# A change to a kernel

A Trainium2 kernel in raw Bass. Each change is traced through the code before it is run; then its result is given, and at the end why.

## The inputs

From the reference program:

~~~python
kernel_name = 'mk_recurrent_d1_jaxref_r4_177763'
_drawn_inputs = setup_inputs
def setup_inputs(seed: int=0):
    np.random.seed(seed)
    _w = jnp.asarray
    def _L0_attn_setup():
        import jax, jax.numpy as jnp
        import numpy as np
        D_INNER = 512
        D_STATE = 16
        DT_RANK = 128
        BATCH = 2
        SEQLEN = 512
        key = jax.random.key(seed)
        ks = jax.random.split(key, 5)
        x = jax.random.normal(ks[0], (BATCH, SEQLEN, D_INNER), dtype=jnp.float32)
        x_proj_w = jax.random.normal(ks[1], (DT_RANK + 2 * D_STATE, D_INNER), dtype=jnp.float32) * (1.0 / np.sqrt(D_INNER))
        dt_proj_w = jax.random.normal(ks[2], (D_INNER, DT_RANK), dtype=jnp.float32) * (1.0 / np.sqrt(DT_RANK))
        dt_proj_b = jax.random.normal(ks[3], (D_INNER,), dtype=jnp.float32) * 0.1
        a_init = jnp.broadcast_to(jnp.arange(1, D_STATE + 1, dtype=jnp.float32)[None, :], (D_INNER, D_STATE))
        A_log = jnp.log(a_init)
        D_param = jnp.ones((D_INNER,), dtype=jnp.float32)
        return {'x': x, 'x_proj_w': x_proj_w, 'dt_proj_w': dt_proj_w, 'dt_proj_b': dt_proj_b, 'A_log': A_log, 'D_param': D_param}
    _L0_attn_in = _L0_attn_setup()
    def _L0_ffn_setup():
        import jax, jax.numpy as jnp
        import numpy as np
        N, S, D = (8, 512, 512)
        O = 512
        E = 8
        K = 2
        key = jax.random.key(seed)
        ks = jax.random.split(key, 5)
        scale_in = 1.0 / np.sqrt(D)
        x = jax.random.normal(ks[0], (N, S, D), dtype=jnp.float32)
        gate_w = jax.random.uniform(ks[1], (D, E), dtype=jnp.float32, minval=-scale_in, maxval=scale_in)
        gate_b = jax.random.uniform(ks[2], (E,), dtype=jnp.float32, minval=-scale_in, maxval=scale_in)
        expert_w = jax.random.uniform(ks[3], (E, D, O), dtype=jnp.float32, minval=-scale_in, maxval=scale_in)
        expert_b = jax.random.uniform(ks[4], (E, O), dtype=jnp.float32, minval=-scale_in, maxval=scale_in)
        return {'x': x, 'gate_w': gate_w, 'gate_b': gate_b, 'expert_w': expert_w, 'expert_b': expert_b}
    _L0_ffn_in = _L0_ffn_setup()
    _d = {'L0_attn_x': _L0_attn_in['x'], 'L0_attn_x_proj_w': _L0_attn_in['x_proj_w'], 'L0_attn_dt_proj_w': _L0_attn_in['dt_proj_w'], 'L0_attn_dt_proj_b': _L0_attn_in['dt_proj_b'], 'L0_attn_A_log': _L0_attn_in['A_log'], 'L0_attn_D_param': _L0_attn_in['D_param'], 'L0_ffn_gate_w': _L0_ffn_in['gate_w'], 'L0_ffn_gate_b': _L0_ffn_in['gate_b'], 'L0_ffn_expert_w': _L0_ffn_in['expert_w'], 'L0_ffn_expert_b': _L0_ffn_in['expert_b']}
    _x0 = _d['L0_attn_x']
    _d['L0_attn_x'] = jax.random.normal(jax.random.fold_in(jax.random.key(seed), 1), (16, 512, 512), dtype=_x0.dtype)
    del _x0
    return _d
def setup_inputs(seed=0):
    import zlib
    import numpy as np
    out = dict(_drawn_inputs(seed))
    spreads = {'L0_attn_D_param': (1.0, 0.2)}
    factors = {}
    for name, (base, spread) in spreads.items():
        noise = np.random.default_rng([zlib.crc32(name.encode()), seed]).standard_normal(out[name].shape)
        drawn = base * np.exp(spread * noise) if base else spread * noise
        out[name] = jnp.asarray(drawn.astype(out[name].dtype))
    for name, factor in factors.items():
        out[name] = (out[name] * factor).astype(out[name].dtype)
    return out
~~~

## The kernel

This version passes the check below. Parts that the changes do not touch are left out, as marked.

~~~python
from contextlib import ExitStack
import concourse.bass as bass
from concourse import mybir
ALU = mybir.AluOpType
ACT = mybir.ActivationFunctionType
AXIS = mybir.AxisListType
F32 = mybir.dt.float32
F32R = mybir.dt.float32r
U32 = mybir.dt.uint32
P = 128
LN_EPS = 1e-5
DA_BANKS = 3
D_SLOTS = 4
QUAD = 4
STEPS = {2: "Z1", 12: "Z2", 21: "NT0", 23: "NT1", 25: "NT2", 27: "NT3", 29: "NX0", 31: "NX1", 33: "Z3",
         42: "NR", 43: "NS", 45: "NK", 49: "NZ0"}
LEAD_STEPS = ["NT0", "NT1", "NT2", "NT3", "NX0", "NX1", "NR", "NS", "NZ0", "NK"]
ORDER = list(STEPS.values())
COPY_LAG = 6
DELTA_LAG = 10
DVE_LAG = 6
GATE_AT = 37
RANK_AT = 48
XD_AT = 11
XD_ADD_AT = 1
POOL_C = (2, 2, 1, 1, 1, 1, 1, 2, 2, 2, 2, 2, 2, 1, 1, 1)
TILES = 15
TILE_AT = {8 + (i * 36) // 10: i for i in range(TILES)}
TURN_LEAD = 4
EVAC_LAG = 1
RELU_LAG = 7
SIG_AT = (29, 32, 45, 48)
OUT_AT = (28, 31, 44, 47)
FIRST_AT = {3: (0, 1), 4: (2, 3)}
SECOND_AT = {5: (0, 1), 6: (2, 3)}
SCATTER_AT = {13: (0, 1), 14: (2, 3, 4), 15: (5, 6, 7)}
def build(nc, x, xw, dw, db, alog, dpar, gw, gb, ew, eb, out):
    B, T, D = x.shape
    R = dw.shape[0]
    N = alog.shape[2]
    E = gw.shape[1]
    DT, TT = D // P, T // P
    UNITS = DT * N
    NQ = N // QUAD
    QUADS = DT * NQ
    PROJ = R + 2 * N + E
    BLK = 2 * TT
    WRING = 3
    CONST = 5 + TILES + E
    CONST_P = CONST + E + 4
    ND = [QUAD - c for c in POOL_C]
    DVE_C = sum(ND)
    ctx = ExitStack()
    with ctx:
        def sb(name, shape, dt=F32):
            return ctx.enter_context(nc.sbuf_tensor(name, shape, dt))
        def psum(name, shape):
            return ctx.enter_context(nc.psum_tensor(name, shape, F32))
        def sem(name):
            return ctx.enter_context(nc.semaphore(name))
        bc_dram = nc.dram_tensor("bc_rows", (B, 2 * N * T), F32, kind="Internal").ap()
        xs_dram = [nc.dram_tensor(f"xs_rows{i}", (TILES * P, D), F32, kind="Internal").ap() for i in range(2)]
        ys_dram = [nc.dram_tensor(f"ys_rows{i}", (TILES * P, D), F32, kind="Internal").ap() for i in range(2)]
# ... lines 64 to 122 left out
        row_u = sb("row_u", [P, 2, BLK], U32)
        xs = sb("xs", [P, 2, D])
        xsT = sb("xsT", [P, 2, DT, P])
        r_sb = sb("r_sb", [P, 2, D])
# ... lines 127 to 135 left out
        xs_in = [sem("xs_in0"), sem("xs_in1")]
        ys_out = [sem("ys_out0"), sem("ys_out1")]
        bc_out = sem("bc_out")
        out_st = [sem(f"out_st{tt}") for tt in range(TT)]
        zero_st = sem("zero_st")
        sorted_st = sem("sorted_st")
        acc_in = [sem(f"acc_in{tt}") for tt in range(TT)]
# ... lines 143 to 165 left out
        row_sum = sem("row_sum")
        rows_ready = sem("rows_ready")
# ... lines 168 to 177 left out
        xt_done = sem("xt_done")
        xst_ready = sem("xst_ready")
        z_done = sem("z_done")
        r_ready = sem("r_ready")
# ... lines 182 to 184 left out
        out_sum = sem("out_sum")
        def from_start(count):
            return max(count, 0) if isinstance(count, int) else count
        def is_last(b):
            return isinstance(b, int) and b == B - 1
        def is_first(b):
            return isinstance(b, int) and b == 0
        def step_no(b, name):
            if b is None:
                return LEAD_STEPS.index(name)
            order = [s for s in ORDER if s[0] != "N"] if is_last(b) else ORDER
            return b * len(ORDER) + (len(LEAD_STEPS) + order.index(name))
        def next_step(b, name):
            return step_no(None, name) if is_first(b) else step_no(b - 1, name)
        def delta_step(b, dt):
            return next_step(b, "NZ0") if dt == 0 else step_no(b, f"Z{dt}")
        def back(j, ring):
            return ring if j >= ring else j + UNITS - max(i for i in range(UNITS) if i % ring == j)
        def on_dve(j):
            return j % QUAD < ND[j // QUAD]
        def dve_no(b, j):
            return b * DVE_C + (sum(ND[:j // QUAD]) + j % QUAD)
        def quad_no(b, q):
            return b * QUADS + q
        def tile_no(b, i):
            return b * TILES + i
        def in_ring(pair, par, i):
            return pair * TILES + (par * TILES + i) // 2
        block = ctx.enter_context(nc.Block())
        def over_batches(eng, body):
            body(0, 0, 0)
            body(1, 1, 0)
            with eng.Fori(1, B // 2 - 1) as i:
                body(i * 2, 0, i)
                body(i * 2 + 1, 1, i)
            body(B - 2, 0, B // 2 - 1)
            body(B - 1, 1, B // 2 - 1)
        @block.sync
        def _(sp):
            def load_x(b):
                if b > 0:
                    sp.wait_ge(proj_done, next_step(b - 1, "NT3") + 1)
                    sp.wait_ge(sorted_st, b * BLK * 16)
                sp.dma_start(xn[:], x[b].rearrange("(t p) d -> p t d", p=P)).then_inc(x_in, 16)
            def zero_rows(i):
                for t in range(0, TILES, TT):
                    n = min(TT, TILES - t)
                    sp.dma_start(xs_dram[i][t * P:(t + n) * P, :].rearrange("(t p) d -> p t d", p=P),
                                 acc[:, 0:n, :]).then_inc(zero_st, 16)
            def send_bc(b):
                sp.wait_ge(proj_used, next_step(b, "NS") + 1)
                sp.dma_start(bc_dram[bass.ds(b, 1), :].rearrange("a (r t) -> (a r) t", t=T),
                             bc_row[:]).then_inc(bc_out, 16)
            def load_bc(b, q, which):
                dst, s, base = (b_sb, b_in, 0) if which == "b" else (c_sb, c_in, N * T)
                src = bc_dram[bass.ds(b, 1), base + q * QUAD * T:base + (q + 1) * QUAD * T]
                src = src.rearrange("a f -> (a f)").partition_broadcast(P)
                sp.dma_start(dst[:, q * QUAD:(q + 1) * QUAD, :].rearrange("p n t -> p (n t)"),
                             src).then_inc(s[q], 16)
            def next_b(b, q):
                sp.wait_ge(dbx_ready, quad_no(b, QUADS - NQ + q) + 1)
                load_bc(b + 1, q, "b")
            def next_c(b, q):
                sp.wait_ge(pp_ready, quad_no(b, QUADS - NQ + q) + 1)
                load_bc(b + 1, q, "c")
            def load_w(b, i):
                g = tile_no(b, i)
                sp.wait_ge(tiles_ready, b + 1)
                sp.wait_ge(z_done, from_start(g - WRING + 1))
                e = sp.value_load(expert_u[0:1, b % 2, i:i + 1], min_val=0, max_val=E - 1)
                sp.dma_start(w_sb[:, i % WRING], ew[bass.ds(e, 1)].rearrange("a (c k) o -> k (a c) o", k=P)
                             ).then_inc(w_in[i % WRING], 16)
            def load_rows(b, i):
                g = tile_no(b, i)
                sp.wait_ge(sorted_st, (b + 1) * BLK * 16)
                sp.wait_ge(xt_done, from_start(g - 1))
                sp.dma_start(xs[:, g % 2], xs_dram[b % 2][i * P:(i + 1) * P, :]).then_inc(xs_in[g % 2], 16)
            def store_rows(b, i):
                g = tile_no(b, i)
                sp.wait_ge(r_ready, g + 1)
                for tt in range(TT):
                    sp.wait_ge(acc_in[tt], from_start((b - 1) * 32))
                sp.dma_start(ys_dram[b % 2][i * P:(i + 1) * P, :], r_sb[:, g % 2]).then_inc(ys_out[g % 2], 16)
            def load_xo(b, tt):
                sp.wait_ge(out_sum, from_start(b * TT + tt - 1))
                sp.dma_start(xo[:, tt % 2], x[b, tt * P:(tt + 1) * P, :]).then_inc(xo_in[tt % 2], 16)
            def store_out(b, tt):
                sp.wait_ge(out_sum, b * TT + tt + 1)
                sp.dma_start(out[b, tt * P:(tt + 1) * P, :], acc[:, tt]).then_inc(out_st[tt], 16)
            load_x(0)
            for dst, src in ((xwg_sb[:, :, 0:R + 2 * N], xw.rearrange("(c k) r -> k c r", k=P)), (dw_sb[:], dw),
                             (db_sb[:], db), (a_sb[:], alog), (dpar_sb[:], dpar),
                             (xwg_sb[:, :, R + 2 * N:], gw.rearrange("(c k) e -> k c e", k=P)),
                             (gb_sb[:], gb.rearrange("a e -> (a e)").partition_broadcast(P)),
                             (s_sb[0:E, 0, 0, :], eb), (s_sb[32:32 + E, 0, 0, :], eb)):
                sp.dma_start(dst, src).then_inc(w_const, 16)
            sp.wait_ge(acc_zero, 1)
            zero_rows(0)
            send_bc(0)
            sp.wait_ge(bc_out, 16)
            for q in range(NQ):
                load_bc(0, q, "b")
                load_bc(0, q, "c")
            zero_rows(1)
            for b in range(B):
                nxt = b < B - 1
                for i in range(TILES):
                    if i < 4 and b > 0:
                        store_rows(b - 1, TILES - 4 + i)
                    if i >= 4:
                        store_rows(b, i - 4)
                    load_w(b, i)
                    load_rows(b, i)
                    if b > 0 and i < NQ - 1:
                        next_c(b - 1, i + 1)
                    if i == 0 and nxt:
                        load_x(b + 1)
                    if i == 13 and nxt:
                        send_bc(b + 1)
                        sp.wait_ge(bc_out, (b + 2) * 16)
                        next_b(b, 0)
                    if i == 14 and nxt:
                        next_b(b, 1)
                        next_b(b, 2)
                        next_b(b, 3)
                        next_c(b, 0)
                    if b > 0:
                        if i == 4:
                            load_xo(b - 1, 0)
                            load_xo(b - 1, 1)
                        if i == 9:
                            store_out(b - 1, 0)
                            load_xo(b - 1, 2)
                        if i == 10:
                            store_out(b - 1, 1)
                            load_xo(b - 1, 3)
                        if i == 13:
                            store_out(b - 1, 2)
                        if i == 14:
                            store_out(b - 1, 3)
            for i in range(TILES - 4, TILES):
                store_rows(B - 1, i)
            for tt in range(TT):
                load_xo(B - 1, tt)
                if tt >= 1:
                    store_out(B - 1, tt - 1)
            store_out(B - 1, TT - 1)
            for tt in range(TT):
                sp.wait_ge(out_st[tt], B * 16)
        @block.gpsimd
        def _(pool):
# ... lines 336 to 345 left out
            for e in range(E):
                nc.gpsimd.memset(seg[:, e * BLK:e * BLK + 1], 0.0).then_inc(const_p, 1)
            nc.gpsimd.affine_select(out=ident[:], in_=ident[:], compare_op=ALU.not_equal, fill=1.0,
                                    base=0, pattern=[[-1, P]], channel_multiplier=1).then_inc(const_p, 1)
# ... lines 350 to 356 left out
            def dbx_quad(b, j):
                dt, q = j // NQ, j % NQ
                if q == 0:
                    pool.wait_ge(u_ready, b * DT + dt + 1)
                if dt == 0:
                    pool.wait_ge(b_in[q], (b + 1) * 16)
                pool.wait_ge(scanned, from_start((quad_no(b, j) - 1) * QUAD))
                nc.gpsimd.tensor_tensor(dbx[:, j % 2], b_sb[:, q * QUAD:(q + 1) * QUAD, :],
                                        u_sb[:, dt % 2, :].unsqueeze(1).to_broadcast([P, QUAD, T]),
                                        ALU.mult).then_inc(dbx_ready, 1)
            def times_c_quad(b, q):
                no = quad_no(b, q)
                if q < NQ:
                    pool.wait_ge(c_in[q], (b + 1) * 16)
                pool.wait_ge(scanned, (no + 1) * QUAD)
                pool.wait_ge(p_ready, dve_no(b, q * QUAD + ND[q] - 1) + 1)
                pool.wait_ge(pp_used, from_start(no - 1))
                n = (q % NQ) * QUAD + ND[q]
                nc.gpsimd.tensor_tensor(pp_sb[:, q % 2, 0:POOL_C[q]], h_sb[:, q % 2, 0:POOL_C[q]],
                                        c_sb[:, n:n + POOL_C[q], :], ALU.mult).then_inc(pp_ready, 1)
            def scatter(b, par, blks):
                if 0 in blks:
                    pool.wait_ge(rows_ready, b + 1)
                    pool.wait_ge(xn_ready, (b + 1) * TT)
                    pool.wait_ge(xt_done, from_start((b - 1) * TILES))
                    pool.wait_ge(zero_st, 2 * 4 * 16)
                    nc.gpsimd.tensor_tensor(pool_pad[:, 0:1], ones[:, 0:1], ones[:, 0:1], ALU.mult)
                for blk in blks:
                    nc.gpsimd.indirect_dma_start(
                        xs_dram[par], bass.IndirectOffsetOnAxis(ap=row_u[:, par, blk:blk + 1], axis=0),
                        xn[:, blk % TT, :], None).then_inc(sorted_st, 16)
            def gather_first(b, par, pair, tts):
                if 0 in tts:
                    pool.wait_ge(ys_out[0], in_ring(pair, par, TILES + 1) * 16)
                    pool.wait_ge(ys_out[1], in_ring(pair, par, TILES) * 16)
                for tt in tts:
                    pool.wait_ge(out_st[tt], b * 16)
                nc.gpsimd.tensor_tensor(pool_pad[:, 1 + tts[0] // 2:2 + tts[0] // 2], ones[:, 0:1], ones[:, 0:1], ALU.mult)
                for tt in tts:
                    nc.gpsimd.indirect_dma_start(
                        acc[:, tt, :], None, ys_dram[par],
                        bass.IndirectOffsetOnAxis(ap=row_u[:, par, tt:tt + 1], axis=0)).then_inc(acc_in[tt], 16)
            def gather_second(b, par, tts):
                for tt in tts:
                    pool.wait_ge(acc_in[tt], b * 32 + 16)
                nc.gpsimd.tensor_tensor(pool_pad[:, 3 + tts[0] // 2:4 + tts[0] // 2], ones[:, 0:1], ones[:, 0:1], ALU.mult)
                for tt in tts:
                    nc.gpsimd.indirect_dma_start(
                        acc[:, tt, :], None, ys_dram[par],
                        bass.IndirectOffsetOnAxis(ap=row_u[:, par, TT + tt:TT + tt + 1], axis=0),
                        compute_op=ALU.add).then_inc(acc_in[tt], 16)
            def batch(b, par, pair):
                before = pair if par else pair - 1
                for j in range(QUADS):
                    dbx_quad(b, j)
                    if is_first(b) and j == 1:
                        scatter(0, 0, range(BLK))
                    if j >= 2:
                        times_c_quad(b, j - 2)
                    elif not is_first(b):
                        times_c_quad(b - 1, j - 2 + QUADS)
                    if not is_first(b):
                        if j in FIRST_AT:
                            gather_first(b - 1, 1 - par, before, FIRST_AT[j])
                        if j in SECOND_AT:
                            gather_second(b - 1, 1 - par, SECOND_AT[j])
                    if not is_last(b) and j in SCATTER_AT:
                        scatter(b + 1, 1 - par, SCATTER_AT[j])
# ... lines 425 to 430 left out
        def _(act):
            def ln_root(b):
                act.wait_ge(bn_done, b * 8 + 3)
                nc.scalar.activation(rstd[:], vpe[:], ACT.Ln).then_inc(ln_act, 1)
                act.wait_ge(ln_act, b * 2 + 1)
                nc.scalar.activation(rstd[:], rstd[:], ACT.Exp, scale=-0.5).then_inc(ln_act, 1)
            def ln_apply(b, tt):
                act.wait_ge(bn_done, (b + 1) * 8)
                nc.scalar.activation(xn[:, tt, :], xn[:, tt, :], ACT.Identity, scale=rstd[:, tt:tt + 1],
                                     bias=shift[:, tt:tt + 1]).then_inc(xn_ready, 1)
            def copy_t(b, par, dt, no):
                act.wait_ge(proj_done, no + 1)
                if dt == 0:
                    act.wait_ge(u_ready, from_start((b - 1) * DT))
                    act.wait_ge(xd_ready, from_start((b - 1) * DT))
                nc.scalar.activation(xT[:, par, dt, :], proj_ps[:], ACT.Copy).then_inc(proj_used, 1)
            def copy_tok(b, pair, no):
                act.wait_ge(proj_done, no + 1)
                act.wait_ge(hot_ready, b)
                nc.scalar.activation(tok[:, 2 * pair:2 * pair + 2, :],
                                     proj_ps[:, 0:2 * PROJ].rearrange("p (t r) -> p t r", r=PROJ),
                                     ACT.Copy).then_inc(proj_used, 1)
            def copy_dun(no):
                act.wait_ge(proj_done, no + 1)
                nc.scalar.activation(dun[:], proj_ps[:], ACT.Copy).then_inc(proj_used, 1)
            def copy_bc(b, no):
                act.wait_ge(proj_done, no + 1)
                act.wait_ge(bc_out, b * 16)
                nc.scalar.activation(bc_row[:], proj_ps[0:2 * N, :], ACT.Copy).then_inc(proj_used, 1)
            def softplus(b, dt, no):
                k = b * DT + dt
                act.wait_ge(proj_done, no + 1)
                act.wait_ge(dbx_ready, from_start((k - 1) * NQ))
                bias = db_sb[:, dt:dt + 1]
                exp_part = u_sb[:, dt % 2, :]
                nc.scalar.activation(exp_part, proj_ps[:], ACT.Abs, bias=bias).then_inc(sp_step, 1)
                nc.scalar.activation(proj_ps[:], proj_ps[:], ACT.Relu, bias=bias).then_inc(sp_max, 1)
                act.wait_ge(sp_step, k * 2 + 1)
                nc.scalar.activation(exp_part, exp_part, ACT.Exp, scale=-1.0).then_inc(sp_step, 1)
                act.wait_ge(sp_step, k * 2 + 2)
                nc.scalar.activation(exp_part, exp_part, ACT.Ln, bias=1.0).then_inc(sp_ready, 1)
            def keep_delta(b, dt):
                act.wait_ge(u_ready, b * DT + dt + 1)
                nc.scalar.activation(delta[:, dt % 2, :], proj_ps[:], ACT.Copy).then_inc(proj_used, 1)
            def times_d(b, par, dt):
                act.wait_ge(proj_used, next_step(b, f"NT{dt}") + 1)
                act.wait_ge(xd_used, b * DT + dt)
                nc.scalar.activation(xD[:], xT[:, par, dt, :], ACT.Copy,
                                     scale=dpar_sb[:, dt:dt + 1]).then_inc(xd_ready, 1)
            def da_unit(b, j):
                dt, n = j // N, j % N
                u = b * UNITS + j
                if n == 0:
                    act.wait_ge(proj_used, delta_step(b, dt) + 1)
                r = back(j, DA_BANKS)
                before, of = (j - r, b) if j >= r else (j - r + UNITS, b - 1)
                if on_dve(before):
                    act.wait_ge(p_ready, from_start(dve_no(of, before) + 1))
                else:
                    act.wait_ge(scanned, from_start(u - r + 1))
                nc.scalar.activation(scan_ps[:, j % DA_BANKS, :], delta[:, dt % 2, :], ACT.Exp,
                                     scale=a_sb[:, dt, n:n + 1]).then_inc(da_ready, 1)
            def copy_y(b, par, dt):
                k = b * DT + dt
                act.wait_ge(p_used, dve_no(b, dt * N + N - QUAD + ND[dt * NQ + NQ - 1] - 1) + 1)
                act.wait_ge(pp_used, (k + 1) * NQ)
                act.wait_ge(out_sum, from_start((b - 1) * TT))
                nc.scalar.activation(s_sb[:, par, :, dt * P:(dt + 1) * P], y_ps[:, dt % 2],
                                     ACT.Copy).then_inc(y_used, 1)
            def keep_turned(b, par, i):
                g = tile_no(b, i)
                act.wait_ge(xt_done, g + 1)
                act.wait_ge(z_done, from_start(g - 1))
                nc.scalar.activation(xsT[:, (par * TILES + i) % 2], xt_ps[:], ACT.Copy).then_inc(xst_ready, 1)
            def tile_relu(b, par, pair, i):
                slot = (par * TILES + i) % 2
                act.wait_ge(z_done, tile_no(b, i) + 1)
                act.wait_ge(ys_out[slot], in_ring(pair, par, i) * 16)
                nc.scalar.activation(r_sb[:, slot], z_ps[:], ACT.Relu, scale=0.5).then_inc(r_ready, 1)
            def sigmoid(b, tt, copied):
                act.wait_ge(y_used, copied)
                c = b * TT * 2 + tt * 2
                z = y_ps[:, tt // 2].rearrange("p t q -> p (t q)")
                act.wait_ge(acc_in[tt], (b + 1) * 32)
                act.wait_ge(out_sum, from_start(b * TT + tt))
                nc.scalar.activation(z, acc[:, tt], ACT.Exp, scale=-1.0).then_inc(sig_step, 1)
                act.wait_ge(sig_step, c + 1)
                nc.scalar.activation(z, z, ACT.Ln, bias=1.0).then_inc(sig_step, 1)
                act.wait_ge(sig_step, c + 2)
                nc.scalar.activation(z, z, ACT.Exp, scale=-1.0).then_inc(sig_ready, 1)
# ... lines 521 to 528 left out
            for dt in range(DT):
                copy_t(0, 0, dt, step_no(None, f"NT{dt}"))
            for pair in range(2):
                copy_tok(0, pair, step_no(None, f"NX{pair}"))
            copy_dun(step_no(None, "NR"))
            copy_bc(0, step_no(None, "NS"))
            softplus(0, 0, step_no(None, "NZ0"))
            keep_delta(0, 0)
            act.wait_ge(a_ready, 1)
            def batch(b, par, pair):
                nxt = not is_last(b)
                for j in range(UNITS):
                    if j == 14 and nxt:
                        ln_root(b + 1)
                    if j in (18, 19) and nxt:
                        ln_apply(b + 1, 2 * (j - 18))
                        ln_apply(b + 1, 2 * (j - 18) + 1)
                    name = STEPS.get(j - COPY_LAG)
                    if name and (nxt or name[0] != "N"):
                        no = step_no(b, name)
                        if name[:2] == "NT":
                            copy_t(b + 1, 1 - par, int(name[2]), no)
                        elif name[:2] == "NX":
                            copy_tok(b + 1, int(name[2]), no)
                        elif name == "NR":
                            copy_dun(no)
                        elif name == "NS":
                            copy_bc(b + 1, no)
                        elif name == "NZ0":
                            softplus(b + 1, 0, no)
                        elif name[0] == "Z":
                            softplus(b, int(name[1]), no)
                    name = STEPS.get(j - DELTA_LAG)
                    if name == "NZ0" and nxt:
                        keep_delta(b + 1, 0)
                    elif name and name[0] == "Z":
                        keep_delta(b, int(name[1]))
                    if j == 0:
                        times_d(b, par, 0)
                    if j % N == XD_AT and j // N < DT - 1:
                        times_d(b, par, j // N + 1)
                    if j - EVAC_LAG in TILE_AT:
                        keep_turned(b, par, TILE_AT[j - EVAC_LAG])
                    if j - RELU_LAG in TILE_AT:
                        tile_relu(b, par, pair, TILE_AT[j - RELU_LAG])
                    if j - RELU_LAG + UNITS in TILE_AT and not is_first(b):
                        tile_relu(b - 1, 1 - par, pair if par else pair - 1, TILE_AT[j - RELU_LAG + UNITS])
                    if j % N == 12:
                        if j >= N:
                            copy_y(b, par, j // N - 1)
                        elif not is_first(b):
                            copy_y(b - 1, 1 - par, DT - 1)
                    if j in SIG_AT and not is_first(b):
                        sigmoid(b - 1, SIG_AT.index(j), b * DT + SIG_AT.index(j) // 2 + 1)
                    da_unit(b, j)
            over_batches(act, batch)
            for j in range(RELU_LAG):
                if j - RELU_LAG + UNITS in TILE_AT:
                    tile_relu(B - 1, 1, B // 2 - 1, TILE_AT[j - RELU_LAG + UNITS])
            copy_y(B - 1, 1, DT - 1)
            for tt in range(TT):
                sigmoid(B - 1, tt, B * DT)
        @block.vector
        def _(dve):
            def ln_stats(b, tt):
                dve.wait_ge(x_in, (b + 1) * 16)
                nc.vector.bn_stats(stats[:, tt, :], xn[:, tt, :]).then_inc(bn_done if tt == TT - 1 else bn_part, 1)
            def ln_var(b):
                dve.wait_ge(bn_part, (b + 1) * (TT - 1))
                dve.wait_ge(bn_done, b * 8 + 1)
                nc.vector.memset(pad[:], 0.0)
                for tt in range(TT):
                    last = nc.vector.bn_aggr(mv[:, tt, :], stats[:, tt, :])
                last.then_inc(bn_done, 1)
                dve.wait_ge(bn_done, b * 8 + 2)
                nc.vector.tensor_scalar(vpe[:], mv[:, :, 1], LN_EPS, None, ALU.add).then_inc(bn_done, 1)
            def ln_newton(b):
                dve.wait_ge(ln_act, b * 2 + 2)
                c = b * 8 + 3
                nc.vector.tensor_tensor(newt[:], rstd[:], rstd[:], ALU.mult).then_inc(bn_done, 1)
                dve.wait_ge(bn_done, c + 1)
                nc.vector.tensor_tensor(newt[:], newt[:], vpe[:], ALU.mult).then_inc(bn_done, 1)
                dve.wait_ge(bn_done, c + 2)
                nc.vector.tensor_scalar(newt[:], newt[:], -0.5, 1.5, ALU.mult, ALU.add).then_inc(bn_done, 1)
                dve.wait_ge(bn_done, c + 3)
                nc.vector.tensor_tensor(rstd[:], rstd[:], newt[:], ALU.mult).then_inc(bn_done, 1)
                dve.wait_ge(bn_done, c + 4)
                nc.vector.scalar_tensor_tensor(shift[:], mv[:, :, 0], -1.0, rstd[:], ALU.mult,
                                               ALU.mult).then_inc(bn_done, 1)
            def delta_u(b, par, dt):
                k = b * DT + dt
                dve.wait_ge(sp_ready, k + 1)
                dve.wait_ge(sp_max, k + 1)
                nc.vector.tensor_tensor(proj_ps[:], proj_ps[:], u_sb[:, dt % 2, :], ALU.add).then_inc(d_sum, 1)
                dve.wait_ge(d_sum, k + 1)
                dve.wait_ge(proj_used, next_step(b, f"NT{dt}") + 1)
                nc.vector.tensor_tensor(u_sb[:, dt % 2, :], proj_ps[:], xT[:, par, dt, :],
                                        ALU.mult).then_inc(u_ready, 1)
            GATE_CHAIN = 5
            def gate(b):
                dve.wait_ge(proj_used, next_step(b, "NX1") + 1)
                c = b * GATE_CHAIN
                nc.vector.tensor_tensor(logit[:], tok[:, :, R + 2 * N:],
                                        gb_sb[:].unsqueeze(1).to_broadcast([P, TT, E]), ALU.add).then_inc(gate_step, 1)
                dve.wait_ge(gate_step, c + 1)
                nc.vector.memset(pad[:], 0.0)
                for tt in range(TT):
                    last = nc.vector.max(top[:, tt, :], logit[:, tt, :])
                last.then_inc(gate_step, 1)
                dve.wait_ge(gate_step, c + 2)
                nc.vector.memset(pad[:], 0.0)
                for tt in range(TT):
                    last = nc.vector.max_index(topi[:, tt, :], top[:, tt, :], logit[:, tt, :])
                last.then_inc(gate_step, 1)
                dve.wait_ge(gate_step, c + 3)
                nc.vector.tensor_copy(topf[:], topi[:]).then_inc(gate_step, 1)
                dve.wait_ge(gate_step, c + 4)
                nc.vector.tensor_tensor(hot[:, :, 0:TT], iota[:, 0:E].unsqueeze(2).to_broadcast([P, E, TT]),
                                        topf[:, :, 0].unsqueeze(1).to_broadcast([P, E, TT]),
                                        ALU.is_equal).then_inc(gate_step, 1)
                nc.vector.tensor_tensor(hot[:, :, TT:BLK], iota[:, 0:E].unsqueeze(2).to_broadcast([P, E, TT]),
                                        topf[:, :, 1].unsqueeze(1).to_broadcast([P, E, TT]),
                                        ALU.is_equal).then_inc(hot_ready, 1)
            RANK_CHAIN = 9
            def rank(b, par):
# ... lines 654 to 682 left out
                nc.vector.tensor_scalar(expert_f[:], expert_f[:], float(E - 1), None, ALU.min).then_inc(tiles_min, 1)
                dve.wait_ge(proj_used, next_step(b, "NK") + 1)
                nc.vector.tensor_tensor(place[:], place[:], hot[:], ALU.mult).then_inc(place_hot, 1)
                dve.wait_ge(tiles_min, b + 1)
                nc.vector.tensor_copy(expert_u[:, par, :], expert_f[:]).then_inc(tiles_ready, 1)
                nc.vector.tensor_scalar(expert_hot[:, par, :], expert_f[:], pidx[:, 0:1], None,
                                        ALU.is_equal).then_inc(ehot_ready, 1)
                dve.wait_ge(place_hot, b + 1)
                nc.vector.tensor_reduce(row_f[:], place[:].rearrange("p e k -> p k e"), AXIS.X,
                                        ALU.add).then_inc(row_sum, 1)
                dve.wait_ge(row_sum, b + 1)
                nc.vector.tensor_copy(row_u[:, par, :], row_f[:]).then_inc(rows_ready, 1)
            def scan(b, j):
                u = b * UNITS + j
                q, r = j // QUAD, j % QUAD
                dve.wait_ge(da_ready, u + 1)
                if r == 0:
                    dve.wait_ge(dbx_ready, quad_no(b, q) + 1)
                bank = scan_ps[:, j % DA_BANKS, :]
                state = bank
                if not on_dve(j):
                    dve.wait_ge(pp_ready, from_start(quad_no(b, q) - 1))
                    state = h_sb[:, q % 2, r - ND[q], :]
                nc.vector.tensor_tensor_scan(state, bank, dbx[:, q % 2, r, :], 0.0,
                                             ALU.mult, ALU.add).then_inc(scanned, 1)
            def times_c(b, j):
                dt, n = j // N, j % N
                u = b * UNITS + j
                dve.wait_ge(scanned, u + 1)
                if dt == 0 and n % QUAD == 0:
                    dve.wait_ge(c_in[n // QUAD], (b + 1) * 16)
                dve.wait_ge(p_used, from_start(dve_no(b, j) - D_SLOTS + 1))
                nc.vector.tensor_tensor(p_sb[:, dve_no(0, j) % D_SLOTS, :], scan_ps[:, j % DA_BANKS, :], c_sb[:, n, :],
                                        ALU.mult).then_inc(p_ready, 1)
            def combine(b, par, tt):
                c = b * TT * 2 + tt * 2
                z = y_ps[:, tt // 2].rearrange("p t q -> p (t q)")
                dve.wait_ge(sig_ready, b * TT + tt + 1)
                dve.wait_ge(acc_in[tt], (b + 1) * 32)
                nc.vector.tensor_tensor(z, z, acc[:, tt], ALU.mult).then_inc(out_step, 1)
                dve.wait_ge(y_used, (b + 1) * DT)
                dve.wait_ge(out_step, c + 1)
                nc.vector.tensor_tensor(z, z, s_sb[:, par, tt], ALU.mult).then_inc(out_step, 1)
                dve.wait_ge(out_step, c + 2)
                dve.wait_ge(xo_in[tt % 2], (b * 2 + tt // 2 + 1) * 16)
                nc.vector.tensor_tensor(acc[:, tt], z, xo[:, tt % 2], ALU.add).then_inc(out_sum, 1)
# ... lines 729 to 747 left out
            delta_u(0, 0, 0)
            gate(0)
            dve.wait_ge(eb_step, 7)
            rank(0, 0)
            def batch(b, par, pair):
                nxt = not is_last(b)
                for j in range(UNITS):
                    scan(b, j)
                    if nxt:
                        if j in (8, 9):
                            ln_stats(b + 1, 2 * (j - 8))
                            ln_stats(b + 1, 2 * (j - 8) + 1)
                        if j == 10:
                            ln_var(b + 1)
                        if j == 14:
                            ln_newton(b + 1)
                        if j == GATE_AT:
                            gate(b + 1)
                        if j == RANK_AT:
                            rank(b + 1, 1 - par)
                    name = STEPS.get(j - DVE_LAG)
                    if name and name[0] == "Z":
                        delta_u(b, par, int(name[1]))
                    if name == "NZ0" and nxt:
                        delta_u(b + 1, 1 - par, 0)
                    if j in OUT_AT and not is_first(b):
                        combine(b - 1, 1 - par, OUT_AT.index(j))
                    if j >= 1 and on_dve(j - 1):
                        times_c(b, j - 1)
# ... lines 777 to 780 left out
        def _(pe):
            def bank_free(no):
                pe.wait_ge(proj_used, no)
            def turn_x(b, dt, no):
                bank_free(no)
                if dt == 0:
                    pe.wait_ge(xn_ready, (b + 1) * TT)
                for tt in range(TT):
                    last = nc.tensor.matmul(proj_ps[:, tt * P:(tt + 1) * P], xn[:, tt, dt * P:(dt + 1) * P],
                                            ident[:], start=True, stop=True, is_transpose=True)
                last.then_inc(proj_done, 1)
            def x_proj_gate(par, half, no):
                bank_free(no)
                for tt in (2 * half, 2 * half + 1):
                    for c in range(DT):
                        last = nc.tensor.matmul(proj_ps[:, (tt % 2) * PROJ:(tt % 2 + 1) * PROJ],
                                                xT[:, par, c, tt * P:(tt + 1) * P], xwg_sb[:, c, :],
                                                start=(c == 0), stop=(c == DT - 1))
                last.then_inc(proj_done, 1)
            def turn_tok(lo, hi, no):
                bank_free(no)
                for tt in range(TT):
                    last = nc.tensor.matmul(proj_ps[0:hi - lo, tt * P:(tt + 1) * P], tok[:, tt, lo:hi],
                                            ident[:], start=True, stop=True, is_transpose=True)
                last.then_inc(proj_done, 1)
            def count_rows(b, no):
                bank_free(no)
                pe.wait_ge(hot_ready, b + 1)
                flat = hot[:].rearrange("p e k -> p (e k)")
                nc.tensor.matmul(proj_ps[:, 0:E * BLK], tri[:], flat, start=True, stop=True)
                nc.tensor.matmul(proj_ps[:, E * BLK:2 * E * BLK], ones[:, 0:1].to_broadcast([P, P]), flat,
                                 start=True, stop=True).then_inc(proj_done, 1)
            def dt_proj(dt, no):
                bank_free(no)
                nc.tensor.matmul(proj_ps[:], dw_sb[:, dt * P:(dt + 1) * P], dun[:],
                                 start=True, stop=True).then_inc(proj_done, 1)
            def turn_rows(b, par, pair, i):
                g = tile_no(b, i)
                slot = (par * TILES + i) % 2
                pe.wait_ge(xs_in[slot], (in_ring(pair, par, i) + 1) * 16)
                pe.wait_ge(xst_ready, g)
                for c in range(DT):
                    last = nc.tensor.matmul(xt_ps[:, c, :], xs[:, slot, c * P:(c + 1) * P], ident[:],
                                            start=True, stop=True, is_transpose=True)
                last.then_inc(xt_done, 1)
            def tile(b, par, i):
                g = tile_no(b, i)
                slot = (par * TILES + i) % 2
                pe.wait_ge(xst_ready, g + 1)
                pe.wait_ge(w_in[i % WRING], (b * (TILES // WRING) + i // WRING + 1) * 16)
                if i == 0:
                    pe.wait_ge(ehot_ready, b + 1)
                pe.wait_ge(r_ready, g)
                for c in range(DT):
                    nc.tensor.matmul(z_ps[:], xsT[:, slot, c, :], w_sb[:, i % WRING, c, :],
# ... lines 836 to 860 left out
            def add_y_quad(b, q):
                y = y_ps[:, (q // NQ) % 2]
                pe.wait_ge(pp_ready, quad_no(b, q) + 1)
                for i in range(POOL_C[q]):
                    for tt in range(TT):
                        last = nc.tensor.matmul(y[:, tt, :], pp_sb[:, q % 2, i, tt * P:(tt + 1) * P], ident[:],
                                                start=False, stop=(q % NQ == NQ - 1 and i == POOL_C[q] - 1),
                                                is_transpose=True, skip_group_check=True)
                last.then_inc(pp_used, 1)
# ... lines 870 to 888 left out
            def batch(b, par, pair):
                for j in range(UNITS):
                    name = STEPS.get(j)
                    if name and name[0] == "N":
                        if not is_last(b):
                            steps_for(name, b + 1, 1 - par, step_no(b, name))
                    elif name:
                        dt_proj(int(name[1]), step_no(b, name))
                    if j + TURN_LEAD in TILE_AT:
                        turn_rows(b, par, pair, TILE_AT[j + TURN_LEAD])
                    if j in TILE_AT:
                        tile(b, par, TILE_AT[j])
                    if on_dve(j):
                        add_y(b, j)
                    if j % QUAD == 2:
                        q = j // QUAD - 2
                        if q >= 0:
                            add_y_quad(b, q)
                        elif not is_first(b):
                            add_y_quad(b - 1, q + QUADS)
# ... lines 909 to 911 left out
_SHAPES = {"out": (16, 512, 512)}
def kernel(L0_attn_x, L0_attn_x_proj_w, L0_attn_dt_proj_w, L0_attn_dt_proj_b, L0_attn_A_log, L0_attn_D_param,
# ... lines 914 to 918 left out
    def lay(a):
        return np.ascontiguousarray(a)
    def by_tile(a):
        a = np.asarray(a)
        return lay(np.moveaxis(a.reshape(a.shape[0] // 128, 128, *a.shape[1:]), 0, 1))
# ... lines 924 to 936 left out
    args = [nc.dram_tensor(f"in_{n}", a.shape, mb.dt.from_np(a.dtype), kind="ExternalInput").ap()
            for n, a in arrays.items()]
    out = nc.dram_tensor("out", _SHAPES["out"], mb.dt.float32, kind="ExternalOutput").ap()
# ... lines 940 to 943 left out
~~~

## The check

Each version is built for the chip and then run in the instruction-level simulator with its race detector on. The run must end, and the outputs must be finite and agree with the reference within bounds. A version can fail by a data race, a semaphore race, a deadlock, NaN or inf, wrong values, a read of memory that it has not written, or a refusal by the build. The simulator fills memory that was never written with NaN and refuses most reads of bytes that still belong to an earlier tile.

## Change 1, to the kernel above

~~~diff
--- before.py
+++ after.py
@@ -12,28 +12,34 @@
 DA_BANKS = 3
 D_SLOTS = 4
 QUAD = 4
-STEPS = {2: "Z1", 12: "Z2", 21: "NT0", 23: "NT1", 25: "NT2", 27: "NT3", 29: "NX0", 31: "NX1", 33: "Z3",
-         42: "NR", 43: "NS", 45: "NK", 49: "NZ0"}
+STEPS = {2: "Z1", 9: "Z2", 16: "NT0", 18: "NT1", 20: "NT2", 22: "NT3", 24: "NX0", 26: "NX1", 28: "Z3",
+         35: "NK", 40: "NR", 41: "NS", 46: "NZ0"}
 LEAD_STEPS = ["NT0", "NT1", "NT2", "NT3", "NX0", "NX1", "NR", "NS", "NZ0", "NK"]
 ORDER = list(STEPS.values())
 COPY_LAG = 6
 DELTA_LAG = 10
 DVE_LAG = 6
-GATE_AT = 37
-RANK_AT = 48
+STATS_AT = 2
+ROOT_AT = 8
+NEWTON_AT = 8
+APPLY_AT = 11
+GATE_AT = 32
+RANK_AT = 38
 XD_AT = 11
 XD_ADD_AT = 1
-POOL_C = (2, 2, 1, 1, 1, 1, 1, 2, 2, 2, 2, 2, 2, 1, 1, 1)
+POOL_C = (1, 2, 1, 1, 1, 1, 1, 1, 2, 1, 1, 1, 1, 1, 2, 2)
 TILES = 15
 TILE_AT = {8 + (i * 36) // 10: i for i in range(TILES)}
 TURN_LEAD = 4
 EVAC_LAG = 1
 RELU_LAG = 7
-SIG_AT = (29, 32, 45, 48)
+SIG_AT = (29, 31, 45, 47)
 OUT_AT = (28, 31, 44, 47)
 FIRST_AT = {3: (0, 1), 4: (2, 3)}
 SECOND_AT = {5: (0, 1), 6: (2, 3)}
-SCATTER_AT = {13: (0, 1), 14: (2, 3, 4), 15: (5, 6, 7)}
+SCATTER_AT = {10: (0, 1), 11: (2, 3, 4), 12: (5, 6, 7)}
+STORE_LAG = RELU_LAG + 1
+ROWS_AT = (57, 58)
 def build(nc, x, xw, dw, db, alog, dpar, gw, gb, ew, eb, out):
     B, T, D = x.shape
     R = dw.shape[0]
@@ -254,17 +260,6 @@
                 e = sp.value_load(expert_u[0:1, b % 2, i:i + 1], min_val=0, max_val=E - 1)
                 sp.dma_start(w_sb[:, i % WRING], ew[bass.ds(e, 1)].rearrange("a (c k) o -> k (a c) o", k=P)
                              ).then_inc(w_in[i % WRING], 16)
-            def load_rows(b, i):
-                g = tile_no(b, i)
-                sp.wait_ge(sorted_st, (b + 1) * BLK * 16)
-                sp.wait_ge(xt_done, from_start(g - 1))
-                sp.dma_start(xs[:, g % 2], xs_dram[b % 2][i * P:(i + 1) * P, :]).then_inc(xs_in[g % 2], 16)
-            def store_rows(b, i):
-                g = tile_no(b, i)
-                sp.wait_ge(r_ready, g + 1)
-                for tt in range(TT):
-                    sp.wait_ge(acc_in[tt], from_start((b - 1) * 32))
-                sp.dma_start(ys_dram[b % 2][i * P:(i + 1) * P, :], r_sb[:, g % 2]).then_inc(ys_out[g % 2], 16)
             def load_xo(b, tt):
                 sp.wait_ge(out_sum, from_start(b * TT + tt - 1))
                 sp.dma_start(xo[:, tt % 2], x[b, tt * P:(tt + 1) * P, :]).then_inc(xo_in[tt % 2], 16)
@@ -286,44 +281,46 @@
                 load_bc(0, q, "b")
                 load_bc(0, q, "c")
             zero_rows(1)
+            load_w(0, 0)
+            load_w(0, 1)
+            load_x(1)
             for b in range(B):
                 nxt = b < B - 1
                 for i in range(TILES):
-                    if i < 4 and b > 0:
-                        store_rows(b - 1, TILES - 4 + i)
-                    if i >= 4:
-                        store_rows(b, i - 4)
-                    load_w(b, i)
-                    load_rows(b, i)
-                    if b > 0 and i < NQ - 1:
-                        next_c(b - 1, i + 1)
-                    if i == 0 and nxt:
-                        load_x(b + 1)
-                    if i == 13 and nxt:
-                        send_bc(b + 1)
-                        sp.wait_ge(bc_out, (b + 2) * 16)
-                        next_b(b, 0)
-                    if i == 14 and nxt:
-                        next_b(b, 1)
-                        next_b(b, 2)
-                        next_b(b, 3)
-                        next_c(b, 0)
+                    if i + 2 < TILES:
+                        load_w(b, i + 2)
+                    elif nxt:
+                        load_w(b + 1, i + 2 - TILES)
                     if b > 0:
+                        if i < NQ - 1:
+                            next_c(b - 1, i + 1)
                         if i == 4:
                             load_xo(b - 1, 0)
                             load_xo(b - 1, 1)
                         if i == 9:
                             store_out(b - 1, 0)
                             load_xo(b - 1, 2)
-                        if i == 10:
                             store_out(b - 1, 1)
                             load_xo(b - 1, 3)
+                        if i == 12:
+                            store_out(b - 1, 2)
+                    if nxt:
+                        if i == 11:
+                            send_bc(b + 1)
+                        if i == 12:
+                            sp.wait_ge(bc_out, (b + 2) * 16)
+                            next_b(b, 0)
                         if i == 13:
-                            store_out(b - 1, 2)
+                            next_b(b, 1)
+                            if b > 0:
+                                store_out(b - 1, 3)
+                            if b < B - 2:
+                                load_x(b + 2)
                         if i == 14:
-                            store_out(b - 1, 3)
-            for i in range(TILES - 4, TILES):
-                store_rows(B - 1, i)
+                            next_b(b, 2)
+                            next_b(b, 3)
+                            next_c(b, 0)
+            store_out(B - 2, 3)
             for tt in range(TT):
                 load_xo(B - 1, tt)
                 if tt >= 1:
@@ -507,6 +504,19 @@
                 act.wait_ge(z_done, tile_no(b, i) + 1)
                 act.wait_ge(ys_out[slot], in_ring(pair, par, i) * 16)
                 nc.scalar.activation(r_sb[:, slot], z_ps[:], ACT.Relu, scale=0.5).then_inc(r_ready, 1)
+            def load_rows(b, par, i):
+                slot = (par * TILES + i) % 2
+                act.wait_ge(xt_done, from_start(tile_no(b, i) - 1))
+                if i < 2:
+                    act.wait_ge(sorted_st, (b + 1) * BLK * 16)
+                nc.scalar.dma_start(xs[:, slot], xs_dram[par][i * P:(i + 1) * P, :]).then_inc(xs_in[slot], 16)
+            def store_rows(b, par, i):
+                slot = (par * TILES + i) % 2
+                act.wait_ge(r_ready, tile_no(b, i) + 1)
+                if i == 0:
+                    for tt in range(TT):
+                        act.wait_ge(acc_in[tt], from_start((b - 1) * 32))
+                nc.scalar.dma_start(ys_dram[par][i * P:(i + 1) * P, :], r_sb[:, slot]).then_inc(ys_out[slot], 16)
             def sigmoid(b, tt, copied):
                 act.wait_ge(y_used, copied)
                 c = b * TT * 2 + tt * 2
@@ -535,14 +545,16 @@
             softplus(0, 0, step_no(None, "NZ0"))
             keep_delta(0, 0)
             act.wait_ge(a_ready, 1)
+            load_rows(0, 0, 0)
+            load_rows(0, 0, 1)
             def batch(b, par, pair):
                 nxt = not is_last(b)
                 for j in range(UNITS):
-                    if j == 14 and nxt:
+                    if j == ROOT_AT and nxt:
                         ln_root(b + 1)
-                    if j in (18, 19) and nxt:
-                        ln_apply(b + 1, 2 * (j - 18))
-                        ln_apply(b + 1, 2 * (j - 18) + 1)
+                    if j in (APPLY_AT, APPLY_AT + 1) and nxt:
+                        ln_apply(b + 1, 2 * (j - APPLY_AT))
+                        ln_apply(b + 1, 2 * (j - APPLY_AT) + 1)
                     name = STEPS.get(j - COPY_LAG)
                     if name and (nxt or name[0] != "N"):
                         no = step_no(b, name)
@@ -569,10 +581,18 @@
                         times_d(b, par, j // N + 1)
                     if j - EVAC_LAG in TILE_AT:
                         keep_turned(b, par, TILE_AT[j - EVAC_LAG])
+                        if TILE_AT[j - EVAC_LAG] + 2 < TILES:
+                            load_rows(b, par, TILE_AT[j - EVAC_LAG] + 2)
+                    if j in ROWS_AT and nxt:
+                        load_rows(b + 1, 1 - par, ROWS_AT.index(j))
                     if j - RELU_LAG in TILE_AT:
                         tile_relu(b, par, pair, TILE_AT[j - RELU_LAG])
                     if j - RELU_LAG + UNITS in TILE_AT and not is_first(b):
                         tile_relu(b - 1, 1 - par, pair if par else pair - 1, TILE_AT[j - RELU_LAG + UNITS])
+                    if j - STORE_LAG in TILE_AT:
+                        store_rows(b, par, TILE_AT[j - STORE_LAG])
+                    if j - STORE_LAG + UNITS in TILE_AT and not is_first(b):
+                        store_rows(b - 1, 1 - par, TILE_AT[j - STORE_LAG + UNITS])
                     if j % N == 12:
                         if j >= N:
                             copy_y(b, par, j // N - 1)
@@ -582,9 +602,11 @@
                         sigmoid(b - 1, SIG_AT.index(j), b * DT + SIG_AT.index(j) // 2 + 1)
                     da_unit(b, j)
             over_batches(act, batch)
-            for j in range(RELU_LAG):
-                if j - RELU_LAG + UNITS in TILE_AT:
+            for j in range(STORE_LAG + 1):
+                if j < RELU_LAG and j - RELU_LAG + UNITS in TILE_AT:
                     tile_relu(B - 1, 1, B // 2 - 1, TILE_AT[j - RELU_LAG + UNITS])
+                if j < STORE_LAG and j - STORE_LAG + UNITS in TILE_AT:
+                    store_rows(B - 1, 1, TILE_AT[j - STORE_LAG + UNITS])
             copy_y(B - 1, 1, DT - 1)
             for tt in range(TT):
                 sigmoid(B - 1, tt, B * DT)
@@ -754,12 +776,12 @@
                 for j in range(UNITS):
                     scan(b, j)
                     if nxt:
-                        if j in (8, 9):
-                            ln_stats(b + 1, 2 * (j - 8))
-                            ln_stats(b + 1, 2 * (j - 8) + 1)
-                        if j == 10:
+                        if j in (STATS_AT, STATS_AT + 1):
+                            ln_stats(b + 1, 2 * (j - STATS_AT))
+                            ln_stats(b + 1, 2 * (j - STATS_AT) + 1)
+                        if j == STATS_AT + 2:
                             ln_var(b + 1)
-                        if j == 14:
+                        if j == NEWTON_AT:
                             ln_newton(b + 1)
                         if j == GATE_AT:
                             gate(b + 1)
~~~

### Trace

1. Hunks, in order.
 - Constants: `STEPS` retimed, with NK ahead of NR. LN, gate, rank, sigmoid and scatter moved. `POOL_C` changed (h_sb, pp_sb, p_sb, dve_no).
 - SP `load_rows`/`store_rows` removed.
 - SP prologue and loop: `load_w` two tiles ahead, `load_x` a batch ahead, stores and bc loads moved.
 - ACT gains `load_rows`/`store_rows` as DMAs (xs, xs_in, r_sb, ys_out).
 - ACT prologue, batch and drain: calls at `ROWS_AT`, `STORE_LAG` and after keep_turned.
 - DVE: LN positions.

2. POOL_C. The new sum is 20, so DVE_C = 44. 44 % 4 = 0, so `dve_no(0, j) % D_SLOTS` still walks p_sb consistently across batches. Every entry is 1 or 2, as before, so the `0:POOL_C[q]` slices keep their bounds. Unit 63 remains a Pool unit, so no times_c is lost at `on_dve(j - 1)`. The first unit of every quad is on DVE, so the c_in wait at `n % QUAD == 0` is still executed. Closed.

3. Step numbering. `ORDER` comes from STEPS, and LEAD_STEPS still holds all the N names. Every user goes through `step_no`, so NK before NR renumbers all engines alike. PE issues in dict order, which is ascending in j.

4. Can PE and ACT block each other on proj_ps?
 - Z1 at 2 is released by keep_delta at ACT 12. PE at 9 waits for it. ACT reaches 12 once unit 8 is done, which needs only PE work before 9.
 - Z2 at 9 is released at ACT 19, and PE waits at 16.
 - NX1 at 26 is copied at ACT 32, and PE waits at 28. da_unit(31) needs p_ready of unit 28, whose slot needs unit 22's product used: done by PE.
 - Z3 at 28 is released at ACT 38, and PE waits at 35. keep_turned at ACT 37 needs the turn issued at PE 32: done.
 - NR at 40 is copied at ACT 46, and PE waits at 41. keep_turned at ACT 45 needs the turn at PE 40; copy_y at 44 needs quad 7, added at PE 38. Both done.
 No cycle.

5. Gate and rank. gate at DVE 32 needs copy_tok at ACT 32, which precedes da_unit(32). `count_rows` at PE 35 waits on hot_ready. rank at DVE 38 needs PE 35, which needs ACT 38 and so unit 34 only. Pool scatter at quad 10 waits on `rows_ready`; dbx_quad(10) is issued before it, so DVE is not starved.

6. Delta and u slots. keep_delta for dt=2 at ACT 19 follows da_unit(15), the last reader of delta[0]. dt=3 at 38 follows unit 31, and NZ0 at 56 follows unit 47. softplus Z2 at ACT 15 waits for `dbx_ready` 4, given at Pool quad 3 before gather_first. Closed.

7. LN. ln_var runs at DVE 4, ln_root at ACT 8, ln_newton at DVE 8 after scan(8). scan(8) waits on da_unit(8), which ACT issues after ln_root. ln_apply at ACT 11 needs bn_done 8, from DVE 8. NT0 at PE 16 needs xn_ready from ACT 12. Closed.

8. load_x. The prologue loads x(1) after sorted_st 128. scatter(0) runs at Pool quad 1 and needs zero_st 128, already issued by `zero_rows(1)`. In batch b at i=13, `load_x(b + 2)` waits NT3 of b+1 (PE 22) and sorted_st (b+2)*128 (Pool quad 12). The condition `b < B - 2` gives each of x(2) to x(B-1) once.

9. load_w. For tile g the wait is z_done >= g-2, so tile g-3, the slot's last reader, is done. TILES % 3 = 0 keeps `w_in` counts whole. `load_w(b + 1, 0)` waits tiles_ready b+2, from DVE 38. At SP i=11, send_bc waits ACT 47 while w for tile 13 (PE 54) is already issued. Closed.

10. ACT load_rows. After keep_turned(i) the load for i+2 waits xt_done >= g+1, g being tile i, so xs of that slot has been turned. The turn of tile 2 is at PE 11, its load at ACT 9. `ROWS_AT` 57 and 58 need turns issued at PE 50 and 54. The scattered rows are covered by `sorted_st` for i<2, and later loads are issued after that wait. Only one DMA per xs_in slot is in flight. DMAs on ACT are HWDGE, legal beside SP's.

11. ACT store_rows. It waits r_ready for its own relu at lag 8. Tile 14 goes to j=2 of the next batch; the drain runs relu at j=1 and store at j=2. The slot's next relu waits `ys_out[slot]`. ys_dram[par] was read by the gathers of b-2; the i=0 wait for acc_in (b-1)*32 covers it, and later stores are issued behind it. Further acc_in counts cannot arrive early, because gather_first waits out_st, which follows combine.

12. Output. sigmoid 1 at ACT 31 waits out_sum from DVE 28, whose sigmoid is at ACT 29. Combine at DVE 31 needs ACT 31; combine 3 at 47 needs ACT 47. All precede the matching da_unit and close. store_out(b-1, 3) at i=13 follows DVE 47; the last batch skips it in the loop, and `store_out(B - 2, 3)` supplies it. xo loads 2 and 3 at i=9 need only DVE 28 and 31. What PE waits for before reusing y_ps is in add_y, partly left out.

13. row_u. rank(b+1) writes `row_u[:, par]`, last read by the gathers of b-1, issued at Pool quads 3 to 6 of batch b. Formerly rank at 48 followed combine 3 at 47, which waits `acc_in[3]`. Now rank at 38 follows only combines 0 and 1. Is the write still ordered? First gathers: gather_second waits acc_in, then dbx_ready reaches DVE. Second gathers of tt 0 and 1: the combines at 28 and 31. Second gathers of tt 2 and 3: no printed wait before 38 shows their completion to DVE.
 They are issued at Pool quad 6, and scan(36) waits dbx_ready of quad 9, a later Pool instruction. The Trainium skill says a GpSimd DMA has its descriptors built on Q7 cores 0 and 1, which would consume the offsets at generation. It also warns that successive Pool instructions are no barrier between cores. Completion of a later multiply over all eight cores, however, implies each core has passed its earlier work. So the offset read is ordered if it belongs to generation, but not if it counts until the DMA completes. rank is also partly left out and may hold an acc_in wait. Open, leaning to ordered.

14. expert_u and expert_hot for b-1: load_w, then w_in, then tile on PE, then p_used reaches DVE well before 38. Closed.

15. Weighing. No deadlock, lost count or bad slot was found. The riskiest new access is rank's earlier `tensor_copy(row_u[:, par, :], row_f[:])` against the second gathers of tt 2 and 3. What closes it is `dve.wait_ge(dbx_ready, quad_no(b, q) + 1)` of later quads, if the offsets are read at generation. Next comes ACT's reload of xs, closed by `act.wait_ge(xt_done, from_start(tile_no(b, i) - 1))`. The forecast is a pass, with a data race on row_u as the main alternative.

Verdict before the run: it passes the check (chance of passing: 60 in 100).

### Result

The version failed with a data race.

~~~text
RaceCondition: Single-core race (core 0)
WRITE(row_u) without proper synchronization with prior op READ(row_u) that updates acc_in2 to 32, but this WRITE only waited on acc_in2 >= 16.
Prior Instruction I-4806 :  PL DMACopy out=[dt.float32@acc_set+1024:[[2048, 128], [1, 512]]] in=[dt.float32@ys_rows0_set:[[512, 1920], [1, 512]], dt.uint32@row_u_set+6:[[16, 128], [1, 1]], R[Pool_last_index_4804]] queue=qPoolDynamic mode=Copy oob_is_err=True cce_op=AluOpType.add single_packet=False ant_dge_precooked=False  update:S[acc_in2]+=16
Current Instruction I-9892 : DVE TensorCopy wait:S[row_sum]>=3 out=[dt.uint32@row_u_set:[[16, 128], [1, 8]]] in=[dt.float32@row_f_set:[[8, 128], [1, 8]]]  update:S[rows_ready]++1
~~~

## Trying a fix

Step 13 found this fault. `row_sum` >= 3 marks `rank(2, 0)`, and I-4806 is batch 0's second gather of tt 2, which counts `acc_in2` to 32. The write needs `(b - 1) * 32` on `acc_in`, so the wait belongs directly before the copy into `row_u`.

~~~diff
--- before.py
+++ after.py
@@ -714,4 +714,6 @@
                                         ALU.add).then_inc(row_sum, 1)
                 dve.wait_ge(row_sum, b + 1)
+                for tt in range(TT):
+                    dve.wait_ge(acc_in[tt], from_start((b - 1) * 32))
                 nc.vector.tensor_copy(row_u[:, par, :], row_f[:]).then_inc(rows_ready, 1)
             def scan(b, j):
~~~

For batch 2 the waits ask for 32 on each `acc_in`, so both gathers that read this half of `row_u` have completed, tt 3 included. The gathers are issued at Pool quads 3 to 6, and scans before unit 38 already need later quads, so no deadlock is expected. The next counts for tt 2 and 3 follow combines at 44 and 47. The remaining risk is a second fault in later batches or around left-out lines. Chance of passing: 79 in 100.

The patched version passed the check.

The run confirms that the race is gone and shows no second fault; the patched version was not run on a chip. The patch cures the fault: the write waits for completion of the gathers that read its columns. The waits for tt 0 and 1 repeat what the combines at 28 and 31 give, so a loop over tt 2 and 3 would do. Given up is the overlap of this copy with those gathers; `RANK_AT = 38` stays.

## Why change 1 failed

The rule comes from the message: a DMA's read of its offset tile ends, for the race detector, at the DMA's own completion increment, so a writer on another engine has to be ordered after that full count, by its own wait or through other waits. Before the change, the combines at units 44 and 47 did so ahead of rank at 48. The Trainium skill says Q7 cores build the descriptors; a later `dbx_ready` likely puts the offset read earlier, so harm on a chip is unclear.

The trace in hindsight. Step 13 found the pair, the move past the combines and the missing completion for tt 2 and 3, then set it aside as "leaning to ordered". It let `dbx_ready` from a later multiply vouch for a read made by an asynchronous DMA. The only increment on that DMA is `.then_inc(acc_in[tt], 16)`. The Trainium skill's DMA page names the completion semaphore as the ordering an author has. The printed numbers pointed to the race: `RANK_AT = 38` against `OUT_AT = (28, 31, 44, 47)`. A wait in the left-out part of `rank` could still have covered it; the message shows that none did.

Step 15 then named this write as the riskiest access and closed it with a Pool compute semaphore, which cannot show the DMA's completion. The patched version adds the wait for that completion and keeps the earlier rank.

To carry over. When a write to an indirect DMA's offset tile is moved earlier on another engine, check that the write is still ordered after the full completion count of every such DMA whose offset columns it overwrites, by the writer's own wait or through another engine that waited for it. A semaphore of a later compute instruction on the issuing engine, where that engine was not yet ordered after the full count, does not satisfy this checker.
